# A change to a kernel

A Trainium2 kernel in raw Bass. Each change is traced through the code before it is run; then its result is given, and at the end why.

## The inputs

From the reference program:

~~~python
kernel_name = 'mk_vit_tower_postln_d2_tok_img768_r4_195dc9'
~~~

The reference program's inputs, by name, type and shape:

~~~text
x: float32 [8, 3, 128, 128]
L0_tok_w_patch: float32 [768, 192]
L0_tok_b_patch: float32 [192]
L0_tok_g1: float32 [192]
L0_tok_beta1: float32 [192]
L0_tok_w_qkv: float32 [192, 2304]
L0_tok_w_out: float32 [768, 192]
L0_tok_b_out: float32 [192]
L0_tok_g2: float32 [192]
L0_tok_beta2: float32 [192]
L0_tok_w_ff1: float32 [192, 768]
L0_tok_b_ff1: float32 [768]
L0_tok_w_ff2: float32 [768, 192]
L0_tok_b_ff2: float32 [192]
L0_attn_wq: float32 [4, 192, 192]
L0_attn_wk: float32 [4, 192, 192]
L0_attn_wv: float32 [4, 192, 192]
L0_attn_wo: float32 [4, 192, 192]
L0_attn_w_gate: float32 [192, 768]
L0_attn_w_up: float32 [192, 768]
L0_ffn_v_w: float32 [192]
L0_ffn_v_b: float32 []
L0_ffn_gate_w: float32 [192, 8]
L0_ffn_gate_b: float32 [8]
L0_ffn_w1: float32 [8, 192, 768]
L0_ffn_b1: float32 [8, 768]
L0_ffn_w2: float32 [8, 768, 192]
L0_ffn_b2: float32 [8, 192]
L0_ffn_out_w: float32 [2, 192]
L0_ffn_out_b: float32 [192]
L0_ffn_bk_scale: float32 [192]
L1_attn_log_slope: float32 [12]
L1_attn_Wq: float32 [192, 192]
L1_attn_Wk: float32 [192, 192]
L1_attn_Wv: float32 [192, 192]
L1_attn_Wo: float32 [192, 192]
L1_attn_Wg1: float32 [192, 16]
L1_attn_Wg2: float32 [16, 192]
L1_attn_ln_w: float32 [192]
L1_attn_ln_b: float32 [192]
L1_ffn_moe0_W1: float32 [192, 768]
L1_ffn_moe0_b1: float32 [768]
L1_ffn_moe0_W2: float32 [768, 192]
L1_ffn_moe0_b2: float32 [192]
L1_ffn_A1_W: float32 [5, 192, 768]
L1_ffn_A1_b: float32 [5, 768]
L1_ffn_A2_W: float32 [5, 768, 192]
L1_ffn_A2_b: float32 [5, 192]
L1_ffn_G_W: float32 [6, 192, 2]
L1_ffn_mids: int32 [64]
~~~

## The kernel

This version passes the check below. Parts that the changes do not touch are left out, as marked.

~~~python
from contextlib import ExitStack
import numpy as np
import concourse.bass as bass
from concourse import mybir
F32 = mybir.dt.float32
I32 = mybir.dt.int32
F32R = mybir.dt.float32r
ALU = mybir.AluOpType
ACT = mybir.ActivationFunctionType
AX = mybir.AxisListType
P = 128
B, C, IMG, PATCH = 8, 3, 128, 16
GRID = IMG // PATCH
S = GRID * GRID
T = B * S
NT = T // P
D = 192
DB = D - P
CH = ((0, P), (P, DB))
H = 12
PAIRS = H // 2
DH0 = 64
DH = D // H
MLP = 768
NF = MLP // P
EA = 4
EM = 8
NCLS = 6
NC = NCLS * B
EPS = 1e-5
NEG = -1e30
QK = ((0, 0, P, 0), (1, 0, P, P), (0, P, DB, 2 * P), (1, P, DB, 2 * P + DB))
R_FF1, R_MOE, R_M0, R_A1, R_LNA, R_LNB = 0, NF, NF * 9, NF * 10, NF * 15, NF * 15 + 4
NROWS = R_LNB + 4
TURN_OF = {1: 1, 2: 2, 3: 4, 4: 7}
def vit_tower(nc, a, out):
    ctx = ExitStack()
    with ctx:
# ... lines 39 to 42 left out
        def carve(region):
            at = [0]
# ... lines 45 to 54 left out
        ps = ctx.enter_context(nc.psum_tensor("ps", [P, 8, 512], F32))
        ident = sb("ident", [P, P])
        tok = sb("tok", [P, NT, D])
        xn = sb("xn", [P, NT, D])
        xT = sb("xT", [P, 2, T])
# ... lines 60 to 82 left out
        wqkv = take(2, 3 * H * DH0)
# ... lines 84 to 103 left out
        kbdB = take(B, 2, S)
        vbd = take(2, NT, PAIRS, 2, 2 * DH + 1)
        qm = take(2, B, 2, S)
# ... lines 107 to 111 left out
        oT1 = take(2, T)
        fT = take(EA, 2, T)
# ... lines 114 to 116 left out
        raw = takew(2, EA, 4, D)
        rawg = takew(2, 2, MLP)
# ... lines 119 to 121 left out
        w2s = takew(NSLOT, NF, D)
        m0w2 = takew(NF, D)
        HALF = 2 * 12 * D
        wguT, wT, woT = [], [], []
        for g in range(2):
            taket = carve(turned[:, g * HALF:(g + 1) * HALF])
            for take_one, n in ((wguT, 2 * 2 * D), (wT, 2 * 3 * D), (woT, 2 * D)):
                for e in range(2):
                    v = taket(n)
                    take_one.append(v.rearrange("p (c n) -> p c n", c=2))
# ... lines 132 to 138 stand in the diff
        w1x = [Split(halves[:, w_at[k]:w_at[k] + 3 * MLP], MLP) for k in (1, 0)]
        xs0 = Split(halves[:, HALF:HALF + 4 * T], T, True)
        wqkx = Split(halves[:, 0:HALF], 2 * H * DH0)
# ... lines 142 to 147 left out
        wqk3 = take(2, 2 * D)
        wvo3 = take(2, 2, D)
        wg1 = take(2, 16)
        wg2 = take(D, rows=16)
        take = carve(front)
        hT = take(2, NF, T)
        a1w = take(5, 2, MLP)
        a2w = take(5, NF, D)
        take = carve(turned[:, xs_at:])
        km3 = take(2, B, 2, S)
        q3 = take(B, 4, S)
        q3b = take(B, 2, S)
# ... lines 160 to 172 left out
        gw = take(2, EM)
        gwc = take(2, NCLS, 2)
        vw = take(2, 1)
# ... lines 176 to 188 left out
        xcls = take(2, NC)
# ... lines 190 to 194 left out
        xg = cmp.rearrange("p a b c -> p (a b c)")[:, 0:4 * NC].rearrange("p (a b c) -> p a b c", a=2, b=2)
        ones = ceq.rearrange("p a b c -> p (a b c)")[:, 0:P]
# ... lines 197 to 209 left out
        names = """wpatch_in rows_in bcast_in wqkv_in wout_in ff_in raw_in rawg_in small_in
# ... lines 211 to 213 left out
            wt_mm wt_act wt_dve
            var_ready rstd_ready ln_done xT_mm xT_act xT_dve
            q0_mm k0_mm v0_mm q0_done k0_done v0_done s0_mm sub0 exp0 p0_done t0_mm pT0_done
            pv0_mm oT0_done zeros_made
            tok_mm tok_done bias_added
            mixer_left h_mm h_act y_mm y_half y_done
            qk1_mm qk1_dve qk1_act v1_mm v1_done s1_mm s1_read sub1 exp1 t1_mm pT1_done pv1_mm o1_done
            ot1_mm ot1_done wo1_mm fT_act fT_dve gu_mm silu_done
            lg_mm lg_sub lg_exp comb_done combT_mm combT_done v_mm chain_in feat_out extra_mm extra_done
            gate1_mm gate1_done gate3_mm gate3_done q3_mm q3_done k3_done v3_mm v3_done km_done
# ... lines 224 to 230 stand in the diff
        w2_in = [sem(f"w2_in{i}") for i in range(NSLOT)]
        def col(i):
            return colc[:, i:i + 1]
        def two(bank):
            return ps[:, bank:bank + 2, 0:2 * D]
        def two_t(bank, i):
            return ps[:, bank + i // 2, (i % 2) * D:(i % 2) * D + D]
# ... lines 238 to 248 left out
        def _(sp):
# ... lines 250 to 307 left out
            sp.wait_ge(s["wt_mm"], EA)
            load(m0w2, a["m0w2"].rearrange("(f p) n -> p f n", p=P), "m0_in")
            for e in range(EM):
# ... lines 311 to 313 left out
                for r0, n, at in ((0, P, slice(0, P)), (P, DB, slice(0, DB)), (P, DB, slice(DB, P))):
                    sp.dma_start(w1s[at, k, min(r0, 1)], a["w1"][e, r0:r0 + n]).then_inc(w1_in[k], 16)
# ... lines 316 to 318 left out
                if e == NSLOT - 1:
                    sp.wait_ge(s["gu_mm"], NT)
                    sp.wait_ge(s["silu_done"], NT)
                    sp.wait_ge(s["ln_done"], 3 * NT)
# ... lines 323 to 327 left out
            for b in range(B):
                sp.wait_ge(s["fin_ready"], b // 2 + 1)
                r = S * (b % 2)
                sp.dma_start(o3[b, NCLS:S, :], xn[r + NCLS:r + S, b // 2, :]).then_inc(s["out_done"], 16)
            sp.wait_ge(s["fin_ready"], NT + 1)
            sp.dma_start(o3[:, 0:NCLS, :].rearrange("b i d -> i b d"), clsx[0:NC, :]).then_inc(s["out_done"], 16)
            sp.wait_ge(s["out_done"], 16 * (B + 1))
        @block.gpsimd
        def _(pool):
            steps = [0]
            def link(ins):
                steps[0] += 1
                ins.then_inc(s["pool_step"], 1)
                pool.wait_ge(s["pool_step"], steps[0])
            told = {}
            def tell(ins, name):
                told[name] = told.get(name, 0) + 1
                ins.then_inc(s[name], 1)
                pool.wait_ge(s[name], told[name])
# ... lines 347 to 349 left out
            tell(pool.memset(rowc[:, :], 0.0), "rows_zero")
# ... lines 351 to 353 left out
            for h in range(2):
                r = slice(64 * h, 64 * h + 64)
# ... lines 356 to 361 left out
                                    pattern=[[1, EM], [-1, EM]], channel_multiplier=0))
            link(pool.memset(alt, -1.0))
# ... lines 364 to 369 stand in the diff
                    ins = pool.memset(qbd[64 * h:64 * h + 64, k, :, 1 - h, :], 0.0)
                    if (k, h) != (1, 1):
                        link(ins)
            tell(ins, "zeros_made")
            lns = [0]
            def rsqrt(g, rows=P, n=2):
                lns[0] += 1
                i = slice(2 * g, 2 * g + n)
                pool.wait_ge(s["var_ready"], lns[0])
                link(pool.tensor_scalar(rstd[0:rows, i], mv[0:rows, i, 1], EPS, None, ALU.add))
                tell(pool.tensor_tensor(rstd[0:rows, i], rstd[0:rows, i], neghalf[0:rows, i], ALU.pow), "rstd_ready")
# ... lines 381 to 383 left out
            def add_bias(name, n):
                pool.wait_ge(s["ln_done"], NT * n)
# ... lines 386 to 389 left out
                tell(ins, "bias_added")
# ... lines 391 to 393 left out
            for c, (r0, n) in enumerate(CH):
                for e in range(EA):
# ... lines 396 to 405 stand in the diff
                    r = slice(64 * im, 64 * im + 64)
# ... lines 407 to 409 left out
            tell(ins, "zeros_made")
            pool.wait_ge(s["decay_exp"], 1)
            for h in range(2):
                r = slice(64 * h, 64 * h + 64)
# ... lines 414 to 417 left out
            tell(ins, "decay_done")
            norm()
# ... lines 420 to 425 stand in the diff
            for k in range(2):
                pool.dma_start(frow[k:k + 1].rearrange("o (b n) -> o b n", n=S), chF[:, k, :]).then_inc(s["chF_in"], 16)
# ... lines 428 to 433 stand in the diff
            for i in range(NT):
                ins = pool.tensor_tensor(xn[:, i, :], xn[:, i, :], bc["ln_b"][:, :], ALU.add)
            tell(ins, "bias_added")
# ... lines 437 to 439 left out
            tell(pool.memset(hmix, 0.0), "zeros_made")
            norm()
            rsqrt(0, NC, 1)
        @block.scalar
        def _(act):
# ... lines 445 to 447 left out
            def weights_high(w, raw_w, second=None):
# ... lines 449 to 451 left out
                act.activation(w.both, raw_w[:, 1, 0:w.high.shape[1]], ACT.Copy).then_inc(s["wx_hi"], 1)
            def tokens_out(n, x, bank, norm=None):
# ... lines 454 to 459 left out
                out_of(xT[:, 0, :], ps[:, bank, :], 0).then_inc(s["xT_act"], 1)
                out_of(x.high, ps[:, bank, :], 0).then_inc(s["xs_hiA"], 1)
                act.wait_ge(s["xT_dve"], n)
                out_of(x.both, ps[:, bank + 1, :], 1).then_inc(s["xs_hi"], 1)
            act.wait_ge(s["wqkv_in"], 16)
            weights_high(wqkx, wqkv, s["wqkvB_in"])
            def turned_weights(e):
# ... lines 467 to 470 left out
                act.activation(wguT[e][:, 0, :], ps[:, 4, 0:2 * D], ACT.Copy).then_inc(s["wt_act"], 1)
            act.wait_ge(s["colc_done"], 1)
            tokens_out(1, xs0, 6, norm=0)
            def exp0(hp):
                act.wait_ge(s["sub0"], hp + 1)
                act.activation(p0[:, hp % 2], p0[:, hp % 2], ACT.Exp, scale=DH0 ** -0.5).then_inc(s["exp0"], 1)
# ... lines 477 to 514 left out
            def hidden(dst, bias0, func, tiles=range(NF)):
                for f in tiles:
                    bank = jobs[0] % 4
                    jobs[0] += 1
                    act.wait_ge(s["h_mm"], jobs[0])
                    act.activation(dst[:, f, :], ps[:, bank, :], func, bias=col(bias0 + f)).then_inc(s["h_act"], 1)
# ... lines 521 to 524 left out
            act.activation(xT[:, 0, :], ps[:, 6, :], ACT.Copy).then_inc(s["xT_act"], 1)
# ... lines 526 to 560 left out
            def w1_high(e):
                act.wait_ge(w1_in[e % NSLOT], 48 * (e // NSLOT + 1))
                if e >= 2:
                    act.wait_ge(s["h_mm"], NF * e)
                act.activation(w1x[e % 2].high, w1s[:, e % NSLOT, 0], ACT.Copy)
                act.activation(w1x[e % 2].both, w1s[:, e % NSLOT, 1], ACT.Copy).then_inc(s["w1_hi"], 1)
# ... lines 567 to 571 left out
            for n in range(N1 + 2):
# ... lines 573 to 582 left out
                if t == 1 and e >= 1:
                    act.wait_ge(s["wo1_mm"], 2 * e - 1)
                    act.activation(fT[:, e - 1, 0, :], ps[:, 2, :], ACT.Copy).then_inc(s["fT_act"], 1)
                if n in (N1 - 3, N1 - 2):
                    act.wait_ge(s["v1_mm"], 2 * EA)
                    w1_high(n - (N1 - 3))
            for i in range(NT):
                act.wait_ge(s["gu_mm"], i + 1)
                act.activation(gsb[:, i, :], ps[:, 3 + i, 0:D], ACT.Silu).then_inc(s["silu_done"], 1)
# ... lines 592 to 601 left out
            act.activation(xT[:, 0, :], ps[:, 0, :], ACT.Copy).then_inc(s["xT_act"], 1)
# ... lines 603 to 636 left out
            act.activation(xT[:, 0, :], ps[:, 6, :], ACT.Copy).then_inc(s["xT_act"], 1)
# ... lines 638 to 647 left out
        def _(dve):
            steps = [0]
            def link(ins):
                steps[0] += 1
                ins.then_inc(s["dve_step"], 1)
                dve.wait_ge(s["dve_step"], steps[0])
# ... lines 654 to 660 left out
            link(dve.tensor_scalar(parity[:, 0:1], parity[:, 1:2], -1.0, 1.0, ALU.mult, ALU.add))
# ... lines 662 to 665 left out
            def weights_low(w, raw_w, n):
# ... lines 667 to 670 left out
                dve.tensor_tensor(w.both[DB:P], raw_w[DB:P, 1, 0:k], w.both[DB:P].bitcast(F32),
                                  ALU.subtract).then_inc(s["wx_lo"], 1)
            def tokens_low(x, n):
                dve.wait_ge(s["xs_hiA"], n)
# ... lines 675 to 681 stand in the diff
            def moments(src, g, rows=P, n=2):
                tiles = range(2 * g, 2 * g + n)
# ... lines 684 to 692 left out
            def centre(src, dst, g, rows=P, n=2, done="ln_done"):
                deviation()
                for i in range(2 * g, 2 * g + n):
                    dve.tensor_scalar(dst(i), src(i), mv[0:rows, i, 0:1], rstd[0:rows, i:i + 1],
                                      ALU.subtract, ALU.mult).then_inc(s[done], 1)
# ... lines 698 to 700 left out
            for j in range(2):
                dve.wait_ge(s["patch_mm"], j + 1)
                ins = dve.tensor_tensor(tok[:, 2 * j:2 * j + 2, :],
                                        ps[:, 6 + j, 0:2 * D].rearrange("p (a b) -> p a b", a=2),
                                        bc["b_patch"][:, :].unsqueeze(1).to_broadcast([P, 2, D]), ALU.add)
# ... lines 706 to 710 left out
            for h in range(2):
                r = slice(64 * h, 64 * h + 64)
# ... lines 713 to 715 left out
                centre(of(tok), of(xn), g)
            def turned_weights(e):
# ... lines 718 to 726 stand in the diff
                dve.wait_ge(s["k0_mm"], hp + 1)
                if hp >= 2:
                    dve.wait_ge(s["s0_mm"], hp - 1)
                dve.tensor_copy(kT0[:, hp % 2, :], ps[:, 1, :]).then_inc(s["k0_done"], 1)
            def softmax0_in(hp):
# ... lines 732 to 735 left out
                sc = ps[:, 3 + k, :].rearrange("p (b j) -> p b j", b=B)
                link(dve.tensor_reduce(mx0[:, 0, :], sc, AX.X, ALU.max))
                dve.tensor_tensor(p0[:, k], sc, mx0[:, 0, :].unsqueeze(2).to_broadcast([P, B, S]),
                                  ALU.subtract).then_inc(s["sub0"], 1)
            def softmax0_out(hp):
# ... lines 741 to 744 left out
                dve.tensor_tensor(p0[:, k], p0[:, k], mx0[:, 1, :].unsqueeze(2).to_broadcast([P, B, S]),
                                  ALU.mult).then_inc(s["p0_done"], 1)
# ... lines 747 to 761 left out
            def residual(bank, g):
                toks[0] += 1
                dve.wait_ge(s["tok_mm"], toks[0])
                dve.tensor_tensor(tok2[:, g], tok2[:, g], ps[:, bank + g, 0:2 * D], ALU.add).then_inc(s["tok_done"], 1)
# ... lines 766 to 768 left out
            for g in range(2):
                residual(6, g)
                moments(of(tok), g)
# ... lines 772 to 778 stand in the diff
            residual(6, 0)
            turned_weights(2)
# ... lines 781 to 783 left out
            dve.tensor_copy(xT[0:DB, 1, :], ps[0:DB, 7, :]).then_inc(s["xT_dve"], 1)
            def q_out(e):
                for c, (r0, n) in enumerate(CH):
# ... lines 787 to 789 left out
                    for h in range(2):
                        ins = dve.tensor_scalar(qm[0:n, c, :, h, :],
                                                ps[0:n, 3 + 2 * c, :].rearrange("p (b i) -> p b i", b=B),
                                                parity[0:n, h:h + 1], None, ALU.mult)
# ... lines 794 to 822 left out
            def oT_out(q):
# ... lines 824 to 826 left out
                at = 256 * (q % 2)
# ... lines 828 to 840 left out
            for n in range(N1 + 3):
# ... lines 842 to 847 left out
                elif t == NT - 1 and e < EA - 1:
# ... lines 849 to 853 left out
                elif t == 2 and e >= 1:
                    if e == EA:
# ... lines 856 to 862 stand in the diff
                for i in (2 * g, 2 * g + 1):
                    dve.wait_ge(s["silu_done"], i + 1)
                    ins = dve.tensor_tensor(gsb[:, i, :], gsb[:, i, :], ps[:, 3 + i, D:2 * D], ALU.mult)
# ... lines 866 to 870 left out
            gated(1)
            centre(of(tok), of(xn), 0)
# ... lines 873 to 879 stand in the diff
            link(dve.tensor_scalar(vrow, ps[0:1, 4, :], vb[0:1], 3.0, ALU.add, ALU.min))
            link(dve.tensor_scalar(vrow, vrow, -3.0, -2.0, ALU.max, ALU.add))
            vr = vrow.rearrange("o (b n) -> o b n", n=S)
            dve.tensor_copy(vrev.rearrange("o (b n) -> o b n", n=S), vr[:, :, ::-1]).then_inc(s["chain_in"], 1)
            dve.wait_ge(s["lg_mm"], 1)
            gb = gateb[:, :].unsqueeze(1).to_broadcast([P, NT, EM])
            link(dve.tensor_tensor(lg, ps[:, 5, 0:NT * EM].rearrange("p (a b) -> p a b", a=NT), gb, ALU.add))
            link(dve.tensor_reduce(lmx, lg, AX.X, ALU.max))
            dve.tensor_tensor(lg, lg, lmx.unsqueeze(2).to_broadcast([P, NT, EM]),
# ... lines 889 to 892 left out
            link(dve.tensor_tensor(pr, lg, lmx.unsqueeze(2).to_broadcast([P, NT, EM]), ALU.mult))
# ... lines 894 to 907 left out
            dve.tensor_tensor(comb, comb, lmx.unsqueeze(2).to_broadcast([P, NT, EM]),
                              ALU.mult).then_inc(s["comb_done"], 1)
# ... lines 910 to 921 left out
            def chains_end():
                dve.tensor_tensor(chS[:, :, 0], chS[:, :, 0], alt, ALU.mult).then_inc(s["chain_in"], 1)
# ... lines 924 to 972 left out
            dve.tensor_copy(xT[0:DB, 1, :], ps[0:DB, 1, :]).then_inc(s["xT_dve"], 1)
# ... lines 974 to 992 left out
            for g in range(2):
                dve.wait_ge(s["pv3_mm"], g + 1)
                og = pairs_of(gate3)[:, g]
                dve.tensor_tensor(og, og, ps[:, 4 + g, 0:2 * D], ALU.mult).then_inc(s["og_done"], 1)
            dve.wait_ge(s["xT_mm"], 6)
            dve.tensor_copy(xT[0:DB, 1, :], ps[0:DB, 7, :]).then_inc(s["xT_dve"], 1)
# ... lines 999 to 1005 left out
            def joined(g):
                deviation()
                for i in (2 * g, 2 * g + 1):
                    ins = dve.scalar_tensor_tensor(tok[:, i, :], tok[:, i, :], rstd[:, i:i + 1], xn[:, i, :],
                                                   ALU.mult, ALU.add)
# ... lines 1011 to 1020 left out
                moments(of(tok), g)
# ... lines 1022 to 1041 stand in the diff
            cl = ps[:, 4, 0:2 * NC].rearrange("p (q n) -> p q n", q=2)
            link(dve.tensor_copy(cls_l, cl))
            link(dve.tensor_tensor(cls_s, cls_l[:, 0, :], cls_l[:, 1, :], ALU.max))
            dve.tensor_tensor(cls_l, cls_l, cls_s.unsqueeze(1).to_broadcast([P, 2, NC]),
# ... lines 1046 to 1049 left out
            link(dve.tensor_tensor(cls_l, cls_l, cls_s.unsqueeze(1).to_broadcast([P, 2, NC]), ALU.mult))
            dve.tensor_tensor(cls_m[:, 0, :], cls_l[:, 0, :], cls_l[:, 1, :], ALU.is_gt)
            link(dve.tensor_tensor(cls_m[:, 1, :], cls_l[:, 1, :], cls_l[:, 0, :], ALU.is_gt))
            for i in range(NCLS):
                n = slice(i * B, (i + 1) * B)
# ... lines 1055 to 1087 left out
        def _(pe):
            def mm(o, l, r, start, stop):
                return pe.matmul(o, l, r, start=start, stop=stop)
            def tr(o, i):
                k = i.shape[0]
                return pe.transpose(o, i, ident[0:k, 0:k])
# ... lines 1094 to 1111 left out
            tr(ps[:, 1, 0:NROWS], rowc[0:NROWS, :]).then_inc(s["colc_mm"], 1)
            def turn_weights(e):
# ... lines 1114 to 1116 left out
                if e >= 1:
                    pe.wait_ge(s["wt_act"], e)
                    pe.wait_ge(s["wt_dve"], e)
                for oc, (o0, on) in enumerate(CH):
                    for m in range(3):
                        for ic, (i0, n) in enumerate(CH):
                            bank, at = ((2 if ic else 0), QK[2 * oc + m][3]) if m < 2 else (1, ic * D + o0)
                            tr(ps[0:n, bank, at:at + on], raw[0:on, oc, e, m, i0:i0 + n])
# ... lines 1125 to 1133 stand in the diff
                    pe.matmul(ps[:, bank, 0:P], ident[:, :], ident[:, :], start=True, stop=True)
            def turn_tokens(x, n, normed=None, bank=6, twice=False, halves=None):
                for i in range(NT):
                    if halves:
                        pe.wait_ge(s[halves], i // 2 + 1)
                    if normed:
                        pe.wait_ge(s["ln_done"], NT * (normed - 1) + i + 1)
                    for c, (r0, rn) in enumerate(CH):
                        ins = tr(ps[0:rn, bank + c, i * P:(i + 1) * P], x[:, i, r0:r0 + rn])
                    if twice:
                        ins = mm(ps[DB:P, bank + 1, i * P:(i + 1) * P], x[:, i, P:D], ident[:, :], True, True)
                ins.then_inc(s["xT_mm"], 1)
            def xT_ready(n):
                pe.wait_ge(s["xT_act"], n)
                pe.wait_ge(s["xT_dve"], n)
# ... lines 1149 to 1154 left out
            def split_product(o, w, n, x, turn=0):
                if turn:
                    pe.wait_ge(s["xs_hi"], turn)
                mm(o, w.high[:, n], x.high, True, False)
                mm(o, w.low[:, n], x.high, False, False)
                mm(o, w.both[:, n], x.both, False, False)
# ... lines 1161 to 1174 stand in the diff
                for m, (made, read) in enumerate((("q0_mm", "q0_done"), ("k0_mm", "k0_done"))):
                    if hp >= 1:
                        pe.wait_ge(s[read], hp)
                    at = m * H * DH0 + hp * P
                    split_product(ps[:, m, :], wqkx, slice(at, at + P), xs0,
                                  turn=int(hp == 0 and m == 0)).then_inc(s[made], 1)
            def scores0(hp):
# ... lines 1182 to 1186 left out
                for b in range(B):
                    ins = mm(ps[:, 3 + k, b * S:(b + 1) * S], qbd[:, k, b].rearrange("p h i -> p (h i)"),
                             kT0[:, k, b * S:(b + 1) * S], True, True)
                ins.then_inc(s["s0_mm"], 1)
            def turn0(hp):
# ... lines 1192 to 1195 left out
                for i in range(NT):
                    ins = tr(ps[:, 5, i * P:(i + 1) * P], p0[:, k, 2 * i:2 * i + 2, :].rearrange("p b j -> p (b j)"))
                ins.then_inc(s["t0_mm"], 1)
            def values0(hp):
# ... lines 1200 to 1204 left out
                for b in range(B):
                    r = slice(64 * (b % 2), 64 * (b % 2) + 64)
                    for h in range(2):
                        ins = mm(ps[64 * h:64 * h + 64, 6 + b % 2, b // 2 * S:(b // 2 + 1) * S],
# ... lines 1209 to 1214 stand in the diff
            scores0(0)
            for hp in range(PAIRS):
# ... lines 1217 to 1225 left out
            for i in range(NT):
                for k in range(PAIRS):
                    ins = mm(two_t(6, i), oT0[:, k, i * P:(i + 1) * P], wout[:, k, :], k == 0, k == PAIRS - 1)
# ... lines 1229 to 1237 left out
            pe.wait_ge(s["wt_dve"], 2)
            jobs = [0]
            def up(w, x, tiles=range(NF), turn=0):
                for f in tiles:
                    if jobs[0] >= 4:
                        pe.wait_ge(s["h_act"], jobs[0] - 3)
                    split_product(ps[:, jobs[0] % 4, :], w, slice(f * P, (f + 1) * P), x,
                                  turn if f == 0 else 0).then_inc(s["h_mm"], 1)
                    jobs[0] += 1
# ... lines 1247 to 1256 left out
            up(wffx, xs0, turn=2)
            pe.wait_ge(s["h_act"], jobs[0])
            for i in range(NT):
                for f in range(NF):
                    ins = mm(two_t(6, i), ffh[:, f, i * P:(i + 1) * P], wff2[:, f, :], f == 0, f == NF - 1)
# ... lines 1262 to 1266 left out
            turn_tokens(tok, 3)
            xT_ready(3)
# ... lines 1269 to 1288 stand in the diff
                if t == 0:
                    pe.wait_ge(s["qk1_dve"], 2 * e + 2)
# ... lines 1291 to 1294 left out
                    pe.wait_ge(s["s1_read"], n - 1)
                for m in range(2):
# ... lines 1297 to 1304 stand in the diff
                if n >= 1:
                    pe.wait_ge(s["pT1_done"], n)
                for p in range(PAIRS):
                    ins = tr(ps[:, p // 3, (p % 3) * P:(p % 3 + 1) * P], p1[:, n % 2, p].rearrange("p m j -> p (m j)"))
                ins.then_inc(s["t1_mm"], 1)
            def values1(n):
# ... lines 1311 to 1316 left out
                for p in range(PAIRS):
                    ins = mm(ps[:, 7, p * w:(p + 1) * w], pT1[:, n % 2, p, :],
                             vbd[:, e % 2, t, p].rearrange("p m d -> p (m d)"), True, True)
                ins.then_inc(s["pv1_mm"], 1)
            def turn_o(n):
# ... lines 1322 to 1324 left out
                if n % NT == 0 and n >= NT:
                    pe.wait_ge(s["fT_dve"], n // NT)
                for m in range(2):
                    at = (2 * (n % 2) + m) * P
                    ins = tr(ps[0:96, 2, at:at + P], o1[:, n % 2, m].rearrange("p a d -> p (a d)"))
                ins.then_inc(s["ot1_mm"], 1)
            def join(e, c):
                if c == 0:
                    pe.wait_ge(s["ot1_done"], 2 * e + 2)
# ... lines 1334 to 1349 stand in the diff
            for n in range(N1):
                e, t = divmod(n, NT)
# ... lines 1352 to 1358 left out
                else:
                    if t < NT - 1:
                        scores1(n + 1)
                    elif e < EA - 1:
# ... lines 1363 to 1366 left out
                turn1(n)
                if t == 0 and e >= 1:
# ... lines 1369 to 1375 stand in the diff
            gate_up(0, first)
            values1(N1 - 1)
            turn_o(N1 - 2)
            gate_up(1, first)
            turn_o(N1 - 1)
            gate_up(2, first)
# ... lines 1382 to 1412 stand in the diff
                        ins = tr(ps[0:EM, 6, i * P:(i + 1) * P], comb[:, i, :])
                    ins.then_inc(s["combT_mm"], 1)
                if e == EM - 1:
                    pe.wait_ge(s["chF_in"], 32)
                    pe.wait_ge(s["y_done"], EM - 2)
                    for i in range(NT):
                        mm(two_t(6, i), combT[0:EM, i * P:(i + 1) * P], b2m[0:EM], True, False)
                        ins = mm(two_t(6, i), frow[:, i * P:(i + 1) * P], ow3[0:3], False, True)
                    ins.then_inc(s["extra_mm"], 1)
                if e >= 1:
# ... lines 1423 to 1429 left out
                    pe.wait_ge(s["h_act"], NF * (d + 2))
# ... lines 1431 to 1433 left out
            turn_tokens(xn, 5, 4, bank=0)
            xT_ready(5)
# ... lines 1436 to 1450 stand in the diff
            pe.wait_ge(s["v3_done"], 2)
            def values3(t):
                pe.wait_ge(s["e3_done"], t + 1)
                for m in range(2):
                    for p in range(PAIRS):
                        at = t % 2 * D + p * 2 * DH
                        ins = mm(ps[64 * m:64 * m + 64, 4 + t // 2, at:at + 2 * DH], E3[t // 2][:, t % 2, p, m, :],
                                 vbd3[:, 2 * t + m, p].rearrange("p h d -> p (h d)"), True, True)
                return ins
            for t in range(NT):
                if t >= 2:
                    pe.wait_ge(s["e3_done"], t - 1)
                for m in range(2):
# ... lines 1464 to 1471 stand in the diff
                    for i in range(NT):
                        ins = mm(two_t(6, i), g1T[:, i * P:(i + 1) * P], wg2, True, True)
# ... lines 1474 to 1479 left out
            turn_tokens(gate3, 6, halves="og_done")
# ... lines 1481 to 1487 stand in the diff
            turn_tokens(xn, 7, 5, bank=0, twice=True)
            xT_ready(7)
            def cls(c, n):
# ... lines 1491 to 1502 stand in the diff
            pe.wait_ge(s["wx_lo"], 3)
# ... lines 1504 to 1510 stand in the diff
                class_hidden(x + 1)
                up(wm0x, xs, range(3 + x, 4 + x))
# ... lines 1513 to 1517 left out
            for c, (r0, n) in enumerate(CH):
                ins = tr(ps[0:NC, 2, r0:r0 + n], cls(c, n))
            ins.then_inc(s["clsx_mm"], 1)
            pe.wait_ge(s["hmix_done"], 1)
            for x in range(5):
                for f in range(NF):
                    mm(ps[0:NC, 3, 0:D], hmix[:, x, f, :], a2w[:, x, f, :], x == 0 and f == 0, False)
# ... lines 1525 to 1557 left out
~~~

## The check

Each version is built for the chip and then run in the instruction-level simulator with its race detector on. The run must end, and the outputs must be finite and agree with the reference within bounds. A version can fail by a data race, a semaphore race, a deadlock, NaN or inf, wrong values, a read of memory that it has not written, or a refusal by the build. The simulator fills memory that was never written with NaN and refuses most reads of bytes that still belong to an earlier tile.

## Change 1, to the kernel above

~~~diff
--- before.py
+++ after.py
@@ -132,7 +132,7 @@
         class Split:
             def __init__(self, v, n, tokens=False):
                 self.high, self.low, self.both = (v[:, k * n:(k + 1) * n] for k in range(3))
-                self.lowB = v[0:DB, 3 * n:4 * n] if tokens else None
+                self.lowB = v[:, 3 * n:4 * n] if tokens else None
         halves = nc.alloc_sbuf_tensor_at("halves", [P, 9216], F32R, offset=turned_at)
         xs_at, w_at = HALF - D * 4, (4 * 2 * D, HALF + 4 * 2 * D)
         xs = Split(halves[:, xs_at:xs_at + 4 * T], T, True)
@@ -224,7 +224,7 @@
             e3_mm e3_done pv3_mm og_done decay_exp decay_done dist_ready
             xg_done cl_mm cl_sub cl_exp mcls_done hc_mm hc_add hc_done hmix_done cls_mm clsx_mm
             w1_hi w1_lo xs_hiA xs_hi xs_lo wx_hiA wx_hi wx_lo wqkvB_in bpatch_in
-            fin_ready dve_step pool_step """.split()
+            fin_ready pad_made dve_step pool_step """.split()
         s = {n: sem(n) for n in names}
         x_in = [sem(f"x_in{i}") for i in range(C)]
         w1_in = [sem(f"w1_in{i}") for i in range(NSLOT)]
@@ -364,6 +364,10 @@
             link(pool.memset(alt.rearrange("p (n c) -> p n c", c=2)[:, :, 0], 1.0))
             link(pool.memset(frow, 1.0))
             tell(pool.memset(mcls, 0.0), "consts_made")
+            for v in (wqkv[DB:P, 1, 2 * H * DH0:], gw[DB:P, 1, :], vw[DB:P, 1, :], gwc[DB:P, 1, :, :],
+                      wqk3[DB:P, 1, :], wvo3[DB:P, 0, 1, :], wvo3[DB:P, 1, 1, :]):
+                link(pool.memset(v, 0.0))
+            tell(pool.memset(wg1[DB:P, 1, :], 0.0), "pad_made")
             pool.wait_ge(s["patch_mm"], 2)
             for k in range(2):
                 for h in range(2):
@@ -396,10 +400,17 @@
                     ins = pool.tensor_copy(rawo[0:n, c, e].rearrange("p h (a d) -> p h a d", a=PAIRS),
                                            raw[0:n, c, e, 3, :].rearrange("p (a h d) -> p h a d", a=PAIRS, h=2))
             tell(ins, "rawo_done")
+            pool.wait_ge(s["k0_mm"], PAIRS)
+            link(pool.memset(wT[0][DB:P, 1, :], 0.0))
+            tell(pool.memset(wT[1][DB:P, 1, :], 0.0), "pad_made")
             norm()
             add_bias("b_ff2", 2)
+            pool.wait_ge(s["h_mm"], NF)
+            link(pool.memset(wT[2][DB:P, 1, :], 0.0))
+            tell(pool.memset(wT[3][DB:P, 1, :], 0.0), "pad_made")
             link(pool.memset(kbd, 0.0))
             link(pool.memset(kbdB, 0.0))
+            link(pool.memset(qm[DB:P, 1], 0.0))
             link(pool.memset(vbd, 0.0))
             for k in range(2):
                 for im in range(2):
@@ -420,6 +431,10 @@
             pool.wait_ge(s["chain_in"], 1)
             pool.dma_start(chA[0:8], vrow.rearrange("o (b n) -> o b n", n=S)).then_inc(s["rowmv_in"], 16)
             pool.dma_start(chA[8:16], vrev.rearrange("o (b n) -> o b n", n=S)).then_inc(s["rowmv_in"], 16)
+            pool.wait_ge(s["gu_mm"], NT)
+            pool.wait_ge(s["silu_done"], NT)
+            pool.wait_ge(s["ln_done"], 3 * NT)
+            tell(pool.memset(a1w[DB:P, :, 1, :], 0.0), "pad_made")
             pool.wait_ge(s["chain_in"], 2)
             pool.dma_start(chE, chS[8:16]).then_inc(s["chE_in"], 16)
             pool.wait_ge(s["feat_out"], 1)
@@ -428,6 +443,7 @@
             pool.wait_ge(s["h_mm"], NF * EM)
             link(pool.memset(q3, 0.0))
             link(pool.memset(q3b, 0.0))
+            link(pool.memset(km3[DB:P, 1], 0.0))
             tell(pool.memset(vbd3, 0.0), "zeros_made")
             norm()
             pool.wait_ge(s["xT_mm"], 5)
@@ -675,7 +691,7 @@
                 dve.wait_ge(s["xT_dve"], TURN_OF[n])
                 dve.tensor_tensor(x.low, xT[:, 0, :], x.high.bitcast(F32), ALU.subtract)
                 dve.wait_ge(s["xs_hi"], n)
-                dve.tensor_tensor(x.lowB, xT[0:DB, 1, :], x.both[0:DB].bitcast(F32),
+                dve.tensor_tensor(x.lowB, xT[:, 1, :], x.both.bitcast(F32),
                                   ALU.subtract).then_inc(s["xs_lo"], 1)
             weights_low(wqkx, wqkv, 1)
             lns = [0]
@@ -718,9 +734,10 @@
                 dve.wait_ge(s["wt_mm"], e + 1)
                 dve.tensor_copy(wT[e][0:DB, 1, 0:2 * D], ps[0:DB, 2, 0:2 * D])
                 dve.tensor_copy(woT[e][0:96, :, :], ps[0:96, 3, 0:2 * D].rearrange("p (a b) -> p a b", a=2))
-                dve.tensor_copy(wguT[e][0:DB, 1, :], ps[0:DB, 5, 0:2 * D]).then_inc(s["wt_dve"], 1)
+                r = slice(DB * (e % 2), DB * (e % 2) + DB)
+                dve.tensor_copy(wguT[e - e % 2][r, 1, :], ps[r, 5, 0:2 * D]).then_inc(s["wt_dve"], 1)
             dve.wait_ge(s["xT_mm"], 1)
-            dve.tensor_scalar(xT[0:DB, 1, :], ps[0:DB, 7, :], col(R_LNB)[0:DB], col(R_LNB + 1)[0:DB],
+            dve.tensor_scalar(xT[:, 1, :], ps[:, 7, :], col(R_LNB), col(R_LNB + 1),
                               ALU.mult, ALU.add).then_inc(s["xT_dve"], 1)
             tokens_low(xs0, 1)
             def k0_out(hp):
@@ -772,7 +789,7 @@
                 centre(of(tok), of(xn), g)
                 turned_weights(g)
             dve.wait_ge(s["xT_mm"], 2)
-            dve.tensor_scalar(xT[0:DB, 1, :], ps[0:DB, 7, :], col(R_LNB + 2)[0:DB], col(R_LNB + 3)[0:DB],
+            dve.tensor_scalar(xT[:, 1, :], ps[:, 7, :], col(R_LNB + 2), col(R_LNB + 3),
                               ALU.mult, ALU.add).then_inc(s["xT_dve"], 1)
             tokens_low(xs0, 2)
             dve.wait_ge(s["bias_added"], 2)
@@ -856,7 +873,8 @@
                         w1_low(0)
                         w1_low(1)
                     dve.wait_ge(s["wo1_mm"], 2 * e)
-                    dve.tensor_copy(fT[0:DB, e - 1, 1, :], ps[0:DB, 2, :]).then_inc(s["fT_dve"], 1)
+                    r = slice(DB * ((e - 1) % 2), DB * ((e - 1) % 2) + DB)
+                    dve.tensor_copy(fT[r, (e - 1) // 2 * 2, 1, :], ps[r, 2, :]).then_inc(s["fT_dve"], 1)
                 elif t == 3 and n < N1:
                     oT_out(2 * e)
             def gated(g):
@@ -873,7 +891,7 @@
             moments(of(tok), 1)
             centre(of(tok), of(xn), 1)
             dve.wait_ge(s["xT_mm"], 4)
-            dve.tensor_copy(xT[0:DB, 1, :], ps[0:DB, 1, :]).then_inc(s["xT_dve"], 1)
+            dve.tensor_copy(xT[:, 1, :], ps[:, 1, :]).then_inc(s["xT_dve"], 1)
             tokens_low(xs, 3)
             dve.wait_ge(s["small_in"], 16 * 13)
             dve.wait_ge(s["v_mm"], 1)
@@ -1022,20 +1040,20 @@
             for g in range(2):
                 centre(of(tok), of(xn), g)
             dve.wait_ge(s["xT_mm"], 7)
-            dve.tensor_copy(xT[0:DB, 1, :], ps[0:DB, 1, :]).then_inc(s["xT_dve"], 1)
+            dve.tensor_copy(xT[:, 1, :], ps[:, 1, :]).then_inc(s["xT_dve"], 1)
             dve.wait_ge(s["xT_act"], 7)
             dve.wait_ge(s["xT_dve"], 7)
             for c, (r0, n) in enumerate(CH):
-                ins = dve.tensor_copy(xcls[0:n, c, :].rearrange("p (i b) -> p i b", i=NCLS),
-                                      xT[0:n, c, :].rearrange("p (b n) -> p n b", n=S)[:, 0:NCLS, :])
+                ins = dve.tensor_copy(xcls[:, c, :].rearrange("p (i b) -> p i b", i=NCLS),
+                                      xT[:, c, :].rearrange("p (b n) -> p n b", n=S)[:, 0:NCLS, :])
             ins.then_inc(s["xcls_done"], 1)
             dve.wait_ge(s["xcls_done"], 1)
             dve.memset(ones, 1.0)
             for c, (r0, n) in enumerate(CH):
                 for q in range(2):
-                    ins = dve.tensor_tensor(xg[0:n, c, q, :].rearrange("p (i b) -> p i b", i=NCLS),
-                                            xcls[0:n, c, :].rearrange("p (i b) -> p i b", i=NCLS),
-                                            gwc[0:n, c, :, q:q + 1].to_broadcast([n, NCLS, B]), ALU.mult)
+                    ins = dve.tensor_tensor(xg[:, c, q, :].rearrange("p (i b) -> p i b", i=NCLS),
+                                            xcls[:, c, :].rearrange("p (i b) -> p i b", i=NCLS),
+                                            gwc[:, c, :, q:q + 1].to_broadcast([P, NCLS, B]), ALU.mult)
             ins.then_inc(s["xg_done"], 1)
             tokens_low(xs, 4)
             dve.wait_ge(s["cl_mm"], 1)
@@ -1125,9 +1143,13 @@
                     for h in range(2):
                         tr(ps[0:96, 3, h * D + o0:h * D + o0 + on], rawo[0:on, oc, e, h, :])
                     for m in range(2):
-                        for ic, (i0, n) in enumerate(CH):
-                            ins = tr(ps[0:n, 4 + ic, m * D + o0:m * D + o0 + on],
-                                     rawg[0:on, oc, m, e * D + i0:e * D + i0 + n])
+                        at = m * D + o0
+                        tr(ps[:, 4, at:at + on], rawg[0:on, oc, m, e * D:e * D + P])
+                        tail = rawg[0:on, oc, m, e * D + P:e * D + D]
+                        if e % 2 == 0:
+                            ins = tr(ps[0:DB, 5, at:at + on], tail)
+                        else:
+                            ins = mm(ps[DB:P, 5, at:at + on], tail, ident[0:on, 0:on], True, True)
                 ins.then_inc(s["wt_mm"], 1)
             def keep_busy(n, bank):
                 for _ in range(n):
@@ -1161,14 +1183,14 @@
                 if turn:
                     pe.wait_ge(s["xs_lo"], turn)
                 mm(o, w.high[:, n], x.low, False, False)
-                return mm(o, w.both[0:DB, n], x.lowB, False, True)
+                return mm(o, w.both[:, n], x.lowB, False, True)
             def values_in0(hp):
                 if hp >= 1:
                     pe.wait_ge(s["v0_done"], hp)
                 at = 2 * H * DH0 + hp * P
                 for i in range(NT):
                     for c, (r0, n) in enumerate(CH):
-                        ins = mm(ps[:, 2, i * P:(i + 1) * P], xT[0:n, c, i * P:(i + 1) * P], wqkv[0:n, c, at:at + P],
+                        ins = mm(ps[:, 2, i * P:(i + 1) * P], xT[:, c, i * P:(i + 1) * P], wqkv[:, c, at:at + P],
                                  c == 0, c == 1)
                 ins.then_inc(s["v0_mm"], 1)
             def project0(hp):
@@ -1209,6 +1231,7 @@
                                  v0[r, k, b // 2, 64 * h:64 * h + 64],
                                  pT0[r, k, b // 2, 64 * h:64 * h + 64], True, True)
                 ins.then_inc(s["pv0_mm"], 1)
+            pe.wait_ge(s["pad_made"], 1)
             values_in0(0)
             pe.wait_ge(s["wx_lo"], 1)
             project0(0)
@@ -1269,20 +1292,21 @@
             pe.wait_ge(s["wt_act"], 4)
             pe.wait_ge(s["wt_dve"], 4)
             pe.nop().then_inc(s["mixer_left"], 1)
+            pe.wait_ge(s["pad_made"], 3)
             def project1(e):
                 for x in range(3):
                     if x == 2 and e >= 1:
                         pe.wait_ge(s["s1_read"], NT * e)
                     for k, (k0, kn) in enumerate(CH):
-                        ins = mm(ps[:, 3 + x, :], wT[e][0:kn, k, x * P:(x + 1) * P], xT[0:kn, k, :], k == 0, k == 1)
+                        ins = mm(ps[:, 3 + x, :], wT[e][:, k, x * P:(x + 1) * P], xT[:, k, :], k == 0, k == 1)
                     ins.then_inc(s["qk1_mm"], 1)
             def values_in(e):
                 for j in range(2):
                     for m in range(2):
                         i = 2 * j + m
                         for k, (k0, kn) in enumerate(CH):
-                            ins = mm(ps[:, 5 + j, m * D:m * D + D], xT[0:kn, k, i * P:(i + 1) * P],
-                                     wT[e][0:kn, k, 2 * D:3 * D], k == 0, k == 1)
+                            ins = mm(ps[:, 5 + j, m * D:m * D + D], xT[:, k, i * P:(i + 1) * P],
+                                     wT[e][:, k, 2 * D:3 * D], k == 0, k == 1)
                     ins.then_inc(s["v1_mm"], 1)
             def scores1(n):
                 e, t = divmod(n, NT)
@@ -1297,8 +1321,8 @@
                     b, bank = 2 * t + m, 3 + 2 * (n % 2) + m
                     mm(ps[:, bank, 0:4 * S], qm[:, 0, b].rearrange("p h i -> p (h i)"),
                        kbd[:, b].rearrange("p a j -> p (a j)"), True, True)
-                    ins = mm(ps[:, bank, 4 * S:6 * S], qm[0:DB, 1, b].rearrange("p h i -> p (h i)"),
-                             kbdB[0:DB, b].rearrange("p a j -> p (a j)"), True, True)
+                    ins = mm(ps[:, bank, 4 * S:6 * S], qm[:, 1, b].rearrange("p h i -> p (h i)"),
+                             kbdB[:, b].rearrange("p a j -> p (a j)"), True, True)
                 ins.then_inc(s["s1_mm"], 1)
             def turn1(n):
                 pe.wait_ge(s["exp1"], n + 1)
@@ -1334,16 +1358,15 @@
                 else:
                     pe.wait_ge(s["fT_act"], e + 1)
                 r0, n = CH[c]
+                at = DB * (e % 2) if c else 0
                 for h in range(2):
-                    ins = mm(ps[0:n, 2, :], woT[e][0:96, h, r0:r0 + n], oT1[0:96, h, :], h == 0, h == 1)
+                    ins = mm(ps[at:at + n, 2, :], woT[e][0:96, h, r0:r0 + n], oT1[0:96, h, :], h == 0, h == 1)
                 ins.then_inc(s["wo1_mm"], 1)
             pe.wait_ge(s["zeros_made"], 2)
-            def gate_up(i, experts, chunks=(0, 1)):
-                for e in experts:
-                    for c in chunks:
-                        r0, n = CH[c]
-                        ins = mm(ps[:, 3 + i, 0:2 * D], fT[0:n, e, c, i * P:(i + 1) * P], wguT[e][0:n, c, :],
-                                 e == 0 and c == 0, e == EA - 1 and c == 1)
+            def gate_up(i, chunks):
+                for e, c in chunks:
+                    ins = mm(ps[:, 3 + i, 0:2 * D], fT[:, e, c, i * P:(i + 1) * P], wguT[e][:, c, :],
+                             e == 0 and c == 0, e == EA - 2 and c == 1)
                 return ins
             project1(0)
             N1 = EA * NT
@@ -1369,7 +1392,7 @@
                     turn_o(n - 1)
                 elif t >= 2:
                     turn_o(n - 2)
-            first = range(EA - 1)
+            first = ((0, 0), (1, 0), (2, 0), (0, 1))
             pe.wait_ge(s["fT_act"], EA - 1)
             pe.wait_ge(s["fT_dve"], EA - 1)
             pe.wait_ge(s["s1_read"], N1)
@@ -1382,31 +1405,34 @@
             join(EA - 1, 0)
             gate_up(3, first)
             join(EA - 1, 1)
-            last = (EA - 1,)
             pe.wait_ge(s["fT_act"], EA)
-            gate_up(0, last, (0,))
-            gate_up(1, last, (0,))
+            gate_up(0, ((3, 0),))
+            gate_up(1, ((3, 0),))
             pe.wait_ge(s["fT_dve"], EA)
-            gate_up(0, last, (1,)).then_inc(s["gu_mm"], 1)
-            gate_up(1, last, (1,)).then_inc(s["gu_mm"], 1)
-            gate_up(2, last).then_inc(s["gu_mm"], 1)
-            gate_up(3, last).then_inc(s["gu_mm"], 1)
+            gate_up(0, ((2, 1),)).then_inc(s["gu_mm"], 1)
+            gate_up(1, ((2, 1),)).then_inc(s["gu_mm"], 1)
+            gate_up(2, ((3, 0), (2, 1))).then_inc(s["gu_mm"], 1)
+            gate_up(3, ((3, 0), (2, 1))).then_inc(s["gu_mm"], 1)
             keep_busy(14, 2)
             turn_tokens(xn, 4, 3, bank=0, twice=True)
             xT_ready(4)
-            pe.wait_ge(s["small_in"], 16 * 13)
-            for c, (r0, n) in enumerate(CH):
-                ins = mm(ps[0:1, 4, :], vw[0:n, c, :], xT[0:n, c, :], c == 0, c == 1)
-            ins.then_inc(s["v_mm"], 1)
-            for i in range(NT):
-                for c, (r0, n) in enumerate(CH):
-                    ins = mm(ps[:, 5, i * EM:(i + 1) * EM], xT[0:n, c, i * P:(i + 1) * P], gw[0:n, c, :],
-                             c == 0, c == 1)
-            ins.then_inc(s["lg_mm"], 1)
+            def gates():
+                pe.wait_ge(s["small_in"], 16 * 13)
+                for c in range(2):
+                    ins = mm(ps[0:1, 4, :], vw[:, c, :], xT[:, c, :], c == 0, c == 1)
+                ins.then_inc(s["v_mm"], 1)
+                for i in range(NT):
+                    for c in range(2):
+                        ins = mm(ps[:, 5, i * EM:(i + 1) * EM], xT[:, c, i * P:(i + 1) * P], gw[:, c, :],
+                                 c == 0, c == 1)
+                ins.then_inc(s["lg_mm"], 1)
             for e in range(EM + 1):
                 if e < EM:
                     pe.wait_ge(s["w1_lo"], e + 1)
-                    up(w1x[e % 2], xs, turn=3 if e == 0 else 0)
+                    if e == 0:
+                        up(w1x[0], xs, range(2), turn=3)
+                        gates()
+                    up(w1x[e % 2], xs, range(2 if e == 0 else 0, NF))
                 if e == 1:
                     pe.wait_ge(s["comb_done"], 1)
                     for i in range(NT):
@@ -1436,15 +1462,15 @@
             pe.wait_ge(s["s3_in"], 16 * 15)
             for x in range(3):
                 for k, (k0, kn) in enumerate(CH):
-                    ins = mm(ps[:, x, :], wqk3[0:kn, k, x * P:(x + 1) * P], xT[0:kn, k, :], k == 0, k == 1)
+                    ins = mm(ps[:, x, :], wqk3[:, k, x * P:(x + 1) * P], xT[:, k, :], k == 0, k == 1)
                 ins.then_inc(s["q3_mm"], 1)
             for i in range(NT):
                 for k, (k0, kn) in enumerate(CH):
-                    ins = mm(two_t(4, i), xT[0:kn, k, i * P:(i + 1) * P], wvo3[0:kn, 0, k, :], k == 0, k == 1)
+                    ins = mm(two_t(4, i), xT[:, k, i * P:(i + 1) * P], wvo3[:, 0, k, :], k == 0, k == 1)
                 if i % 2:
                     ins.then_inc(s["v3_mm"], 1)
             for c, (r0, n) in enumerate(CH):
-                ins = mm(ps[0:16, 7, :], wg1[0:n, c, :], xT[0:n, c, :], c == 0, c == 1)
+                ins = mm(ps[0:16, 7, :], wg1[:, c, :], xT[:, c, :], c == 0, c == 1)
             ins.then_inc(s["gate1_mm"], 1)
             pe.wait_ge(s["q3_done"], 2)
             pe.wait_ge(s["km_done"], 2)
@@ -1464,8 +1490,8 @@
                     b, bank = 2 * t + m, 2 * (t % 2) + m
                     mm(ps[:, bank, 0:4 * S], km3[:, 0, b].rearrange("p h i -> p (h i)"),
                        q3[:, b].rearrange("p a i -> p (a i)"), True, True)
-                    ins = mm(ps[:, bank, 4 * S:6 * S], km3[0:DB, 1, b].rearrange("p h i -> p (h i)"),
-                             q3b[0:DB, b].rearrange("p a i -> p (a i)"), True, True)
+                    ins = mm(ps[:, bank, 4 * S:6 * S], km3[:, 1, b].rearrange("p h i -> p (h i)"),
+                             q3b[:, b].rearrange("p a i -> p (a i)"), True, True)
                 ins.then_inc(s["e3_mm"], 1)
                 if t == 0:
                     pe.wait_ge(s["gate1_done"], 1)
@@ -1481,7 +1507,7 @@
             xT_ready(6)
             for i in range(NT):
                 for k, (k0, kn) in enumerate(CH):
-                    ins = mm(two_t(0, i), xT[0:kn, k, i * P:(i + 1) * P], wvo3[0:kn, 1, k, :], k == 0, k == 1)
+                    ins = mm(two_t(0, i), xT[:, k, i * P:(i + 1) * P], wvo3[:, 1, k, :], k == 0, k == 1)
                 if i % 2:
                     ins.then_inc(s["tok_mm"], 1)
             keep_busy(25, 2)
@@ -1491,12 +1517,13 @@
                 return xcls[0:n, c, :]
             pe.wait_ge(s["xcls_done"], 1)
             pe.wait_ge(s["a_in"], 16 * 15)
+            pe.wait_ge(s["pad_made"], 4)
             def class_hidden(x):
                 if x >= 2:
                     pe.wait_ge(s["hc_add"], x - 1)
                 for f in range(NF):
                     for c, (r0, n) in enumerate(CH):
-                        ins = mm(ps[:, 6 + x % 2, f * NC:(f + 1) * NC], a1w[0:n, x, c, f * P:(f + 1) * P], cls(c, n),
+                        ins = mm(ps[:, 6 + x % 2, f * NC:(f + 1) * NC], a1w[:, x, c, f * P:(f + 1) * P], xcls[:, c, :],
                                  c == 0, c == 1)
                 ins.then_inc(s["hc_mm"], 1)
             class_hidden(0)
@@ -1504,7 +1531,7 @@
             up(wm0x, xs, range(2), turn=4)
             pe.wait_ge(s["xg_done"], 1)
             for c, (r0, n) in enumerate(CH):
-                ins = mm(ps[:, 4, 0:2 * NC], ones[0:n], xg[0:n, c].rearrange("p q n -> p (q n)"), c == 0, c == 1)
+                ins = mm(ps[:, 4, 0:2 * NC], ones, xg[:, c].rearrange("p q n -> p (q n)"), c == 0, c == 1)
             ins.then_inc(s["cl_mm"], 1)
             up(wm0x, xs, range(2, 3))
             for x in range(3):
~~~

### Trace

1. The hunks, in order.
- `Split.lowB` grows from 64 to 128 rows (halves).
- New semaphore `pad_made`.
- Pool start: memsets of rows 64:128 of `wqkv`, `gw`, `vw`, `gwc`, `wqk3`, `wvo3`, `wg1`; pad_made 1.
- Pool: memsets of `wT[0..1]` after k0_mm 6 (pad_made 2), `wT[2..3]` after h_mm 6 (pad_made 3), and `qm[DB:P, 1]`.
- Pool: `a1w[DB:P]` memset after gu_mm, silu_done, ln_done; pad_made 4.
- Pool: `km3[DB:P, 1]` memset after h_mm 48.
- DVE: `tokens_low` on 128 rows; `wguT` chunk 1 packs experts in pairs by rows; `xT` chunk 1 copied on 128 rows at turns 1, 2, 4, 7; `fT` chunk 1 packed likewise; `xcls` and `xg` on 128 rows.
- PE: odd-e tails go by matmul to ps[64:128, 5]; the fifth split product, values, q/k, scores, gates and class products run with K=128; `join` writes bank 2 at row 64 for odd e; `gate_up` takes (e, c) pairs; `gates()` moves inside expert 0; waits on pad_made 1, 3, 4.

2. Counts of pad_made. Only Pool raises it, through `tell`, which waits for its own count. The values run 1, 2, 3, 4 and PE waits for 1, 3, 4. One producer in order: this closes.

3. Packed `wguT`. For e=1, `mm(ps[DB:P, 5, at:at + on], tail, ident[0:on, 0:on], ...)` gives a [64, on] output, the transpose of `tail`, at partitions 64:128. DVE copies `ps[64:128, 5]` to `wguT[0][64:128, 1]`; e=3 goes to `wguT[2][64:128, 1]`. Input and output share their rows. PE waits wt_act e and wt_dve e before reusing the banks. Closed.

4. Packed `fT`. `join(1, 1)` writes ps[64:128, 2], and DVE at e=2 uses r = 64:128 and slot (1)//2*2 = 0. Experts 2 and 3 go to slot 2. `first` = (0,0),(1,0),(2,0),(0,1) needs chunk 1 of experts 0 and 1, and `pe.wait_ge(s["fT_dve"], EA - 1)` gives 3. The last pairs (3,0),(2,1) follow fT_act 4 and fT_dve 4. start is at (0,0), stop at (2,1), and each of eight logical halves appears once: (0,1) carries experts 0 and 1, (2,1) carries 2 and 3. Closed.

5. Layout of `halves`, in fp32 columns. HALF = 2*12*192 = 4608. In each half, wguT takes 2*768 = 1536, wT takes 2*1152, woT takes 2*384. So wT[0] is 1536..2688, wT[1] 2688..3840, wT[2] 6144..7296, wT[3] 7296..8448. `wqkx` is 0..4608; `xs0` is 4608..6656, its lowB 6144..6656. `xs_at` = 4608 - 768 = 3840, so `xs` is 3840..5888: high 3840..4352, low ..4864, both 4864..5376, lowB 5376..5888. `w1x[0]` is at 6144..8448 and `w1x[1]` at 1536..3840.

6. Does the memset of wT[0..1] hit live `wqkx`? It waits k0_mm = PAIRS = 6. The last k0 product is the last reader of wqkx, and TensorE matmuls complete in program order according to the Trainium skill's TensorE page. Closed. wT[2] overlaps xs0.lowB, though its chunk 1, 6720..7296, lies past xs0; the memset waits h_mm 6. The ff `up` makes jobs 0..5, so its last product raises h_mm to 6, and `wffx` and xs0 are free. Closed.

7. Full-row `xT` and lowB. Turn 4 and turn 7 are issued with `twice=True`, so ps[64:128, 1] is written. For turn 6 (`gate3`) rows 64:128 of xT chunk 1 keep earlier finite values, multiplied by the zero rows of `wvo3[:, 1, 1]`. Whether wqk3, wvo3 and wg1 share their bytes with an earlier buffer lies in lines left out, so nothing is built on it. The `twice` argument of turns 1 and 2 is in left-out lines too.

8. The `gates()` move. It runs after two tiles of expert 0 and writes banks 4 and 5, while `up` uses banks 0 to 3 by jobs % 4. It sets v_mm and lg_mm once each; DVE waits v_mm 1, then lg_mm 1, after its own `tokens_low(xs, 3)`, which PE needs for turn=3. No cycle: DVE finishes xs_lo before waiting for v_mm. Act's silu and h_act do not depend on v_mm in the printed lines. Closed.

9. The `km3` memset. `take = carve(turned[:, xs_at:])` with `km3 = take(2, B, 2, S)` as the first take puts km3 at 2*8*2*64 = 2048 columns, 3840..5888. That is exactly `xs`. `km3[DB:P, 1]` is columns 4864..5888, rows 64:128, which is rows 64:128 of xs.both and xs.lowB. When does PE stop reading xs?

10. Counting h_mm. The ff product gives 6. Expert e ends at 6*(e + 2): expert 0 at 12, expert 3 at 30, expert 6 at 48, expert 7 at 54. Two other lines agree: `w1_high` waits `NF * e` before it overwrites the slot of expert e-2, and the down product waits `h_act, NF * (d + 2)`. The Pool line is `pool.wait_ge(s["h_mm"], NF * EM)` = 48. This is the end of expert 6, not 7.

11. Was 48 enough for the old memsets? q3 is 5888..7936 and q3b 7936..8960. They cover w1x[0] (6144..8448), last used by expert 6, and miss xs and w1x[1]. So 48 was exact for them. km3 has a different last reader: expert 7, `up(w1x[1], xs, range(0, NF))`, jobs 49 to 54, each with `mm(o, w.both[:, n], x.both, ...)` and `mm(o, w.both[:, n], x.lowB, ...)` over all 128 rows.

12. Is another order present? The two `link` calls before wait only on pool_step, raised by Pool itself. No h_mm wait of 54 nor an xT_mm 5 wait stands between; `pool.wait_ge(s["xT_mm"], 5)` comes after `zeros_made` and `norm()`. Time spent in the q3 and q3b memsets is not an ordering. On the other side, expert 7 waits w1_lo and h_act, neither raised by Pool. So the Pool write and PE reads of the same bytes have no edge. Old code left those rows of km3 alone here.

13. Remaining places. `a1w` memset waits gu_mm, silu_done and ln_done, the same three waits SP uses before its own loads at `e == NSLOT - 1`; rows 64:128 of chunk 1 are separate from a [DB] load. Later tokens_low(xs, 4) overwrites km3 after turn 7, which follows the e3 products on PE. Both close on the printed lines.

14. Weighing. The certain fault is the km3 memset, unordered against expert 7's reads of xs.both and xs.lowB. If the write really lands early it would also zero 64 channels' operand, but the missing edge itself is met first by the race detector. No earlier deadlock or illegal operand was found. The forecast is a data race between Pool and PE on SBUF.

Verdict before the run: it fails with a data race (chance of passing: 6 in 100).

### Result

The version read memory that it had not written, or went out of bounds.

~~~text
RuntimeError: Attempt to read data for sbuf tensor halves_49 (id: 34) accessed memory that's potentially conflicting with
  - turned (line 40, 
~~~

## Trying a fix

Steps 9 to 12 found it. The `km3` memset, released at h_mm 48, writes columns 4864..5888 through `turned`; expert 7's jobs 49 to 54 then likely make the refused read through `halves_49`. The message is cut after `turned (line 40,`. Only that memset must wait for 54.

~~~diff
--- before.py
+++ after.py
@@ -444,4 +444,5 @@
             link(pool.memset(q3, 0.0))
             link(pool.memset(q3b, 0.0))
+            pool.wait_ge(s["h_mm"], NF * (EM + 1))
             link(pool.memset(km3[DB:P, 1], 0.0))
             tell(pool.memset(vbd3, 0.0), "zeros_made")
~~~

At h_mm 54 the last expert product over `xs` has completed, so the padding can take its bytes. Later raises of h_mm come from the same engine, after the counted ones. Expert 7 needs nothing that Pool raises behind this wait, so no cycle appears in the printed lines. `q3` and `q3b` keep their count of 48. The main risk is a second fault hidden so far, such as shared bytes of `wqk3` or `a1w` in left-out lines. Chance of passing: 77 in 100.

The patched version passed the check.

The pass confirms that waiting for 54 removes the refused read; the patched version was not run on a chip. The fault is cured: `km3` is cleared only after expert 7's last product. What is given up is overlap, since the `vbd3` memset behind the new wait is held back as well and could move ahead of it. That PE reads `km3` after the memset likely rests on waits for `zeros_made` in left-out lines.

## Why change 1 failed

The deciding rule is the check's own: most reads are refused while their bytes belong to another tile. Before the change the count of 48 was enough. Of the three buffers that Pool cleared behind it, `q3` and `q3b` do not overlap `xs`; the place of `vbd3` lies in left-out lines, but that version passed the check with this count.

By the code a chip is exposed too, because nothing orders the memset against expert 7. The products on rows 64:128 appear to be correction terms of the split, so the numerical error may be small; its size was not measured.

The trace in hindsight. Steps 9 to 12 reached the pair of lines and the count of 48 against 54, and the passing run bears them out. Step 14 went wrong: "the missing edge itself is met first by the race detector". It assumed which checker speaks first. The description of the check says that the simulator "refuses most reads of bytes that still belong to an earlier tile", and the printed code gives these bytes two names, `halves` and `turned`. A memset through one followed by a read through the other meets that refusal, so a refused read was the result to forecast, since Pool, with only two memsets ahead of this one, was likely to write before expert 7 began.

Step 14 is right that the write would zero rows 64:128 of the operand, but it does not say what they are multiplied by. In `weights_low`, `w.both[DB:P]` takes the result of a subtraction. If the left-out `w1_low` does the same for the experts, those rows add low-part corrections, not the main product.

To carry over. When a memset is added behind an existing wait, recompute the last use, read or write, of the new bytes instead of trusting the count that suited the neighbouring buffers. Where the two sides use differently named overlapping tensors, an early write can surface as a refused read rather than a reported race.
